# A change to a kernel

A Trainium2 kernel in Tile for eight cores. Each change is traced through the code before it is run; then its result is given, and at the end why.

## The inputs

From the reference program:

~~~python
kernel_name = 'mk_seq_preln_d1_jaxref_r4_bbffd6'
~~~

The reference program's inputs, by name, type and shape, before any split over the cores:

~~~text
L0_attn_hidden_states: bfloat16 [16, 1024, 256]
L0_attn_in_proj_w: bfloat16 [1024, 256]
L0_attn_conv_w: bfloat16 [512, 1, 4]
L0_attn_conv_b: bfloat16 [512]
L0_attn_x_proj_w: bfloat16 [192, 128]
L0_attn_dt_proj_w: bfloat16 [512, 16]
L0_attn_dt_proj_b: bfloat16 [512]
L0_attn_A_log: bfloat16 [512, 16]
L0_attn_Dskip: bfloat16 [512]
L0_attn_out_proj_w: bfloat16 [256, 512]
L0_ffn_w_gate: bfloat16 [704, 256]
L0_ffn_w_up: bfloat16 [704, 256]
L0_ffn_w_down: bfloat16 [256, 704]
~~~

## The kernel

This version passes the check below.

~~~python
import concourse.bass as bass
import concourse.tile as tile
from concourse import mybir
ACT = mybir.ActivationFunctionType
ALU = mybir.AluOpType
AX = mybir.AxisListType
F32 = mybir.dt.float32
BF = mybir.dt.bfloat16
I16 = mybir.dt.int16
I32 = mybir.dt.int32
T = 512
NT = T // 128
NJ = T // 32
NC = 4
H, N, D, DM, FI = 4, 16, 128, 256, 704
EPS = 1e-5
GROUPS = [list(range(8))]
ALL8 = ("core_a", "core_b", "hbm")
def input_shard_spec():
    return {
        "L0_attn_hidden_states": (ALL8, None, None),
        "L0_ffn_w_gate": (ALL8, None),
        "L0_ffn_w_up": (ALL8, None),
        "L0_ffn_w_down": (ALL8, None),
    }
def kernel(tc, ins, outs):
    nc = tc.nc
    V, G, S, PE = nc.vector, nc.gpsimd, nc.scalar, nc.tensor
    hs = ins["L0_attn_hidden_states"]
    out = outs[0]
    with (
        tc.sbuf_pool(name="const", bufs=1) as cp,
        tc.sbuf_pool(name="wload", bufs=1) as wl,
        tc.sbuf_pool(name="big", bufs=2) as big,
        tc.sbuf_pool(name="work", bufs=2) as wk,
        tc.sbuf_pool(name="ssm", bufs=2) as sp,
        tc.psum_pool(name="pmm", bufs=3) as pmm,
        tc.psum_pool(name="pb", bufs=2) as pb,
        tc.psum_pool(name="py", bufs=1) as py,
        tc.tile_pool(name="dram", bufs=2, space=bass.MemoryType.DRAM) as dp,
    ):
        live = [0]
        def take(k):
            while live[0] + k > 3:
                yield
            live[0] += k
        def give(k):
            live[0] -= k
        NG = 4
        def bank_f32(shape):
            return pmm.tile(shape, F32, name="mmf", tag="mm")
        def bank_bf():
            return pmm.tile([128, 1024], BF, name="mm", tag="mm")
        def copy(dst, src):
            S.activation(dst, src, ACT.Copy)
        def load_x(c):
            b, q = divmod(c, 2)
            x = big.tile([128, NT, DM], BF, name="x", tag="x", bufs=3)
            nc.sync.dma_start(out=x[:], in_=hs[b, q * T:(q + 1) * T, :].rearrange("(a p) k -> p a k", p=128))
            return x
        x0 = load_x(0)
        win = sp.tile([128, 8, DM], BF, name="win", tag="s4", bufs=3)
        wsrc = ins["L0_attn_in_proj_w"][:, :].rearrange("(a p) k -> p a k", p=128)
        nc.sync.dma_start(out=win[:, 0:4], in_=wsrc[:, 0:4])
        cw = cp.tile([128, H, 4], BF, name="cw")
        nc.scalar.dma_start(out=cw[:], in_=ins["L0_attn_conv_w"][:, :, :].rearrange("(h p) o k -> p h (o k)", p=128))
        xw = cp.tile([96, 2, 128], BF, name="xw")
        nc.scalar.dma_start(out=xw[:], in_=ins["L0_attn_x_proj_w"][:, :].rearrange("(a p) k -> p a k", p=96))
        dtw = cp.tile([128, H, 16], BF, name="dtw")
        nc.scalar.dma_start(out=dtw[:], in_=ins["L0_attn_dt_proj_w"][:, :].rearrange("(h p) k -> p h k", p=128))
        alog = cp.tile([128, H, N], BF, name="alog")
        nc.scalar.dma_start(out=alog[:], in_=ins["L0_attn_A_log"][:, :].rearrange("(h p) k -> p h k", p=128))
        cb = cp.tile([128, H], BF, name="cb")
        dtb = cp.tile([128, H], BF, name="dtb")
        dsk = cp.tile([128, H], BF, name="dsk")
        with nc.allow_non_contiguous_dma(reason="small per-channel vectors"):
            nc.scalar.dma_start(out=cb[:], in_=ins["L0_attn_conv_b"][:].rearrange("(h p) -> p h", p=128))
            nc.scalar.dma_start(out=dtb[:], in_=ins["L0_attn_dt_proj_b"][:].rearrange("(h p) -> p h", p=128))
            nc.scalar.dma_start(out=dsk[:], in_=ins["L0_attn_Dskip"][:].rearrange("(h p) -> p h", p=128))
        nc.sync.dma_start(out=win[:, 4:8], in_=wsrc[:, 4:8])
        wo = sp.tile([128, 2, 1024], BF, name="wo", tag="cc", bufs=2)
        nc.sync.dma_start(out=wo[:, :, 0:512], in_=ins["L0_attn_out_proj_w"][:, :].rearrange("(a p) k -> p a k", p=128))
        wgu = wl.tile([88, 2, DM], BF, name="wgu")
        nc.sync.dma_start(out=wgu[:, 0, :], in_=ins["L0_ffn_w_gate"][:, :])
        nc.sync.dma_start(out=wgu[:, 1, :], in_=ins["L0_ffn_w_up"][:, :])
        wdn = wl.tile([128, 176], BF, name="wdn")
        nc.sync.dma_start(out=wdn[:], in_=ins["L0_ffn_w_down"][:, :].rearrange("m (s f) -> (m s) f", s=4))
        ident = cp.tile([128, 128], BF, name="ident")
        G.memset(ident[:], 0.0)
        G.affine_select(out=ident[:], in_=ident[:], compare_op=ALU.not_equal, fill=1.0,
                        base=0, pattern=[[-1, 128]], channel_multiplier=1)
        neghalf = cp.tile([128, 8], F32, name="neghalf")
        G.memset(neghalf[:], -0.5)
        zero = sp.tile([128, NG, T], BF, name="zero", tag="s4", bufs=3)
        G.memset(zero[:], 0.0)
        bd_d = [dp.tile([H, 32 * 8208], BF, name=f"bd_d{i}", bufs=1) for i in range(2)]
        def zero_dram():
            for t in bd_d:
                for h in range(H):
                    nc.scalar.dma_start(out=t[h, 0:32 * 8192].rearrange("(p f) -> p f", p=128), in_=zero[:].rearrange("p a b -> p (a b)"))
        def quant_w(dst, src, nb, p, half):
            x3 = src.rearrange("p (b i) -> p b i", i=16)
            sc = wl.tile([128, 16], F32, name="qsc")
            inv = wl.tile([128, 16], F32, name="qinv")
            V.tensor_reduce(sc[0:p, 0:nb], x3, AX.X, ALU.max, apply_absolute_value=True)
            V.tensor_scalar(sc[0:p, 0:nb], sc[0:p, 0:nb], 1.0 / 6.0, 1e-12, ALU.mult, ALU.max)
            V.reciprocal(inv[0:p, 0:nb], sc[0:p, 0:nb])
            V.tensor_scalar(inv[0:p, 0:nb], inv[0:p, 0:nb], 1.0 - 2.0 ** -22, None, ALU.mult)
            v = wl.tile([128, 256], F32, name="qv")
            m = wl.tile([128, 256], F32, name="qm")
            vv, mm = v[0:p, 0:nb * 16], m[0:p, 0:nb * 16]
            v3 = vv.rearrange("p (b i) -> p b i", i=16)
            V.tensor_tensor(v3, x3, inv[0:p, 0:nb].unsqueeze(2).to_broadcast([p, nb, 16]), ALU.mult)
            V.tensor_scalar(mm.bitcast(I32), vv.bitcast(I32), 0x7F800000, None, ALU.bitwise_and)
            V.tensor_scalar(mm, mm, 1.0, 6291456.0, ALU.max, ALU.mult)
            V.tensor_tensor(vv, vv, mm, ALU.add)
            V.tensor_tensor(vv, vv, mm, ALU.subtract)
            if half:
                V.tensor_scalar(sc[0:p, 0:nb], sc[0:p, 0:nb], 0.5, None, ALU.mult)
            V.tensor_tensor(dst.rearrange("p (b i) -> p b i", i=16), v3,
                            sc[0:p, 0:nb].unsqueeze(2).to_broadcast([p, nb, 16]), ALU.mult)
        def quant_a(dst, src, nb, last):
            x3 = src.rearrange("p (b i) -> p b i", i=16)
            x4 = src.rearrange("p (b r j) -> p b r j", r=8, j=2)
            sc = wk.tile([128, 64], F32, name="asc", bufs=3)
            inv = wk.tile([128, 64], F32, name="ainv", bufs=3)
            sc2 = wk.tile([128, 64, 2], BF, name="asc2", bufs=3)
            inv2 = wk.tile([128, 64, 2], BF, name="ainv2", bufs=3)
            V.tensor_reduce(sc[:, 0:nb], x3, AX.X, ALU.max, apply_absolute_value=True)
            yield
            V.tensor_scalar(sc[:, 0:nb], sc[:, 0:nb], 1.0 / 6.0, 1e-12, ALU.mult, ALU.max)
            yield
            V.reciprocal(inv[:, 0:nb], sc[:, 0:nb])
            copy(sc2[:, 0:nb, :], sc[:, 0:nb].unsqueeze(2).to_broadcast([128, nb, 2]))
            yield
            V.tensor_copy(inv2[:, 0:nb, :], inv[:, 0:nb].unsqueeze(2).to_broadcast([128, nb, 2]))
            yield
            v = wk.tile([128, 1024], BF, name="av", bufs=2)
            m = wk.tile([128, 1024], BF, name="am", bufs=2)
            vv, mm = v[:, 0:nb * 16], m[:, 0:nb * 16]
            v4 = vv.rearrange("p (b r j) -> p b r j", r=8, j=2)
            V.tensor_tensor(v4, x4, inv2[:, 0:nb, :].unsqueeze(2).to_broadcast([128, nb, 8, 2]), ALU.mult)
            yield
            V.tensor_scalar(mm.bitcast(I16), vv.bitcast(I16), 0x7F80, None, ALU.bitwise_and)
            yield
            V.tensor_scalar(mm, mm, 1.0, 96.0, ALU.max, ALU.mult)
            yield
            V.tensor_tensor(vv, vv, mm, ALU.add)
            yield
            V.tensor_tensor(vv, vv, mm, ALU.subtract)
            yield
            E = V if last else G
            E.tensor_tensor(dst.rearrange("p (b r j) -> p b r j", r=8, j=2), v4,
                            sc2[:, 0:nb, :].unsqueeze(2).to_broadcast([128, nb, 8, 2]), ALU.mult)
            yield
        aneg = cp.tile([128, H * N], F32, name="aneg")
        wct = cp.tile([128, H, 4, 2, 128], BF, name="wct")
        wzt = cp.tile([128, H, 2, 128], BF, name="wzt")
        xwt = cp.tile([128, 192], BF, name="xwt")
        dtwt = cp.tile([16, H, 128], BF, name="dtwt")
        wot = cp.tile([128, H, 2, 128], BF, name="wot")
        dd = cp.tile([128, H, 128], BF, name="dd")
        def transposes(srcs, parts, dst):
            p = srcs[0].shape[0]
            ps = bank_bf()
            for i, s in enumerate(srcs):
                PE.transpose(ps[0:parts, i * p:(i + 1) * p], s, ident[0:p, 0:p])
            copy(dst, ps[0:parts, 0:len(srcs) * p])
        def prep_conv(h):
            ws = sp.tile([128, 8, DM], BF, name="ws", tag="sc", bufs=2)
            for k in range(4):
                V.tensor_scalar(ws[:, k, :], win[:, h, :], cw[:, h, k:k + 1], None, ALU.mult)
            transposes([ws[:, k, kb * 128:(kb + 1) * 128] for k in range(4) for kb in range(2)], 128,
                       wct[:, h].rearrange("p a b c -> p (a b c)"))
        def layernorm(src, dst):
            st = wk.tile([128, NT, 6], F32, name="lnst")
            mv = wk.tile([128, NT, 2], F32, name="lnmv")
            rs = wk.tile([128, NT], F32, name="lnrs")
            for i in range(NT):
                V.bn_stats(st[:, i, :], src(i))
                if i:
                    V.bn_aggr(mv[:, i - 1, :], st[:, i - 1, :])
                if i % 2:
                    yield
            V.bn_aggr(mv[:, NT - 1, :], st[:, NT - 1, :])
            yield
            V.tensor_scalar(rs[:], mv[:, :, 1], EPS, None, ALU.add)
            yield
            G.tensor_tensor(rs[:], rs[:], neghalf[:, 0:NT], ALU.pow)
            yield
            yield
            yield
            for i in range(NT):
                V.tensor_scalar(dst(i), src(i), mv[:, i, 0:1], rs[:, i:i + 1], ALU.subtract, ALU.mult)
                if i % 2:
                    yield
        xnt_of = {}
        fr = {}
        def g_front(c):
            first = c == 0
            x = x0 if first else load_x(c)
            xn = wk.tile([128, NT, DM], BF, name="xn", bufs=1)
            yield from layernorm(lambda i: x[:, i, :], lambda i: xn[:, i, :])
            if first:
                prep_conv(0)
            xnt = big.tile([128, 2, 3 + T], BF, name="xnt", tag="xnt", bufs=2)
            if c % 2 == 0:
                G.memset(xnt[:, :, 0:3], 0.0)
            else:
                G.tensor_copy(xnt[:, :, 0:3], xnt_of[c - 1][:, :, T:T + 3])
            yield from take(1)
            ps = bank_bf()
            for kb in range(2):
                for i in range(NT):
                    PE.transpose(ps[:, (kb * NT + i) * 128:(kb * NT + i + 1) * 128], xn[:, i, kb * 128:(kb + 1) * 128], ident[:])
            yield
            copy(xnt[:, :, 3:3 + T], ps[:].rearrange("p (a b) -> p a b", a=2))
            give(1)
            xnt_of[c] = xnt
            yield
            xh = big.tile([128, H, T], BF, name="xh", tag="xh", bufs=2)
            zs = big.tile([128, H, T], BF, name="zs", tag="zs", bufs=2)
            delta = big.tile([128, H, T], BF, name="delta", tag="delta", bufs=2)
            bt = big.tile([128, NJ * N], BF, name="bt", tag="bt", bufs=1)
            bd = big.tile([128, NJ, 32, N], BF, name="bd", tag="bd", bufs=2)
            dut = big.tile([128, NJ, 128], BF, name="dut", tag="dut", bufs=2)
            f = fr[c] = dict(x=x, xh=xh, zs=zs, cc={}, delta=delta, bd=bd, dut=dut, yz=[])
            bdd = bd_d[c % 2]
            groups = [[0], [1, 2, 3]] if first else [[0, 1, 2, 3]]
            for gi, grp in enumerate(groups):
                lo, hi = grp[0], grp[-1] + 1
                for h in grp:
                    if first and h:
                        prep_conv(h)
                    yield from take(1)
                    ps = bank_f32([128, 512])
                    for k in range(4):
                        for kb in range(2):
                            PE.matmul(ps[:], wct[:, h, k, kb, :], xnt[:, kb, k:k + 512],
                                      start=(k == 0 and kb == 0), stop=(k == 3 and kb == 1))
                        if k == 1:
                            yield
                    yield
                    S.activation(xh[:, h, :], ps[:], ACT.Identity, bias=cb[:, h:h + 1])
                    give(1)
                if first and gi == 0:
                    transposes([xw[:, a, :] for a in range(2)], 128, xwt[:])
                    transposes([dtw[:, h, :] for h in range(H)], 16, dtwt[:].rearrange("p a b -> p (a b)"))
                if gi == len(groups) - 1:
                    if first:
                        transposes([win[:, 4 + h, kb * 128:(kb + 1) * 128] for h in range(H) for kb in range(2)], 128,
                                   wzt[:].rearrange("p a b c -> p (a b c)"))
                        transposes([wo[:, a, hh * 128:(hh + 1) * 128] for hh in range(H) for a in range(2)], 128,
                                   wot[:].rearrange("p a b c -> p (a b c)"))
                    for h in range(H):
                        yield from take(1)
                        ps = bank_f32([128, 512])
                        for kb in range(2):
                            PE.matmul(ps[:], wzt[:, h, kb, :], xnt[:, kb, 3:515], start=(kb == 0), stop=(kb == 1))
                        yield
                        copy(zs[:, h, :], ps[:])
                        give(1)
                    yield
                S.activation(xh[:, lo:hi, :], xh[:, lo:hi, :], ACT.Silu)
                if gi == len(groups) - 1:
                    S.activation(zs[:], zs[:], ACT.Silu)
                yield
                yield from take(1)
                ps = bank_f32([128, 512])
                for h in grp:
                    for j in range(NJ):
                        PE.matmul(ps[32 * h:32 * h + 32, j * N:(j + 1) * N], xh[:, h, 32 * j:32 * j + 32],
                                  xwt[:, h * 48 + 16:h * 48 + 32], start=True, stop=True)
                    if h % 2:
                        yield
                yield
                for h in (grp if len(grp) == 3 else [None]):
                    r = slice(32 * lo, 32 * hi) if h is None else slice(32 * h, 32 * h + 32)
                    copy(bt[r, :], ps[r, 0:NJ * N])
                give(1)
                for h in grp:
                    nc.sync.dma_start(
                        out=bdd[h, :].rearrange("(t x) -> t x", x=8208)[:, 0:8192].rearrange("t (j y) -> t j y", y=512)[:, :, 0:N],
                        in_=bt[32 * h:32 * h + 32, :].rearrange("p (j n) -> p j n", n=N))
                    nc.sync.dma_start(out=bd[32 * h:32 * h + 32, :, :, :].rearrange("p j t n -> p (j t n)"),
                                      in_=bdd[h, 0:32 * 8192].rearrange("(t x) -> t x", x=8192))
                yield
                dus = {}
                for hp in range(lo, hi, 2):
                    hs2 = [h for h in (hp, hp + 1) if h < hi]
                    dtcs, pts = [], []
                    for h in hs2:
                        yield from take(1)
                        pd = bank_f32([128, 512])
                        PE.matmul(pd[0:48, :], xwt[:, h * 48:h * 48 + 48], xh[:, h, :], start=True, stop=True)
                        yield
                        dtc = wk.tile([48, T], BF, name="dtc", bufs=2)
                        copy(dtc[:], pd[0:48, :])
                        give(1)
                        c_d = dp.tile([16, T], BF, name="c_d", bufs=8)
                        nc.sync.dma_start(out=c_d[:, :], in_=dtc[32:48, :])
                        f["cc"][h] = c_d
                        dtcs.append(dtc)
                        yield
                    yield from take(len(hs2))
                    for h, dtc in zip(hs2, dtcs):
                        pt = bank_f32([128, 512])
                        PE.matmul(pt[:], dtwt[:, h, :], dtc[0:16, :], start=True, stop=True)
                        pts.append(pt)
                    yield
                    for h, pt in zip(hs2, pts):
                        S.activation(delta[:, h, :], pt[:], ACT.Softplus, bias=dtb[:, h:h + 1])
                    give(len(hs2))
                    yield
                    for h in hs2:
                        du = wk.tile([128, T], BF, name="du", bufs=4)
                        E = V if first and gi == 0 else G
                        E.tensor_tensor(du[:], delta[:, h, :], xh[:, h, :], ALU.mult)
                        dus[h] = du
                    yield
                if not (first and gi == 0):
                    yield
                    yield
                for half in range(2):
                    yield from take(1)
                    ps = bank_bf()
                    for h in grp:
                        for jj in range(8):
                            j = half * 8 + jj
                            PE.transpose(ps[32 * h:32 * h + 32, jj * 128:(jj + 1) * 128], dus[h][:, 32 * j:32 * j + 32], ident[:])
                        if h % 2:
                            yield
                    yield
                    for h in (grp if len(grp) == 3 else [None]):
                        r = slice(32 * lo, 32 * hi) if h is None else slice(32 * h, 32 * h + 32)
                        copy(dut[r, half * 8:half * 8 + 8, :].rearrange("p a b -> p (a b)"), ps[r, :])
                    give(1)
                    yield
                if first and gi == 0:
                    yield "go"
        carry = [cp.tile([128, H * N], F32, name=f"carry{b}") for b in range(2)]
        NP = NC * H * N // 2
        LAE, LAF, LAC, LAY = 3, 1, 1, 2
        da_of, bp_of, cc_of, s4_of, sc_of, y_of = {}, {}, {}, {}, {}, {}
        def where(i):
            c, r = divmod(i, H * N)
            h, n = divmod(r, N)
            return c, h, n
        def emit_cc(slot):
            c, h, n = where(slot * NG)
            cc = sp.tile([128, NG, T], BF, name="cc", tag="cc", bufs=2)
            nc.sync.dma_start(out=cc[:], in_=fr[c]["cc"][h][n:n + NG, :].unsqueeze(0).to_broadcast([128, NG, T]))
            cc_of[slot] = cc
        def emit_exp(p):
            c, h, n = where(2 * p)
            da = sp.tile([128, 2, T], F32, name="da", bufs=LAE + 1)
            for k in range(2):
                S.activation(da[:, k, :], fr[c]["delta"][:, h, :], ACT.Exp, scale=aneg[:, h * N + n + k:h * N + n + k + 1])
            da_of[p] = da
        def emit_fill(p):
            c, h, n = where(2 * p)
            bd, dut = fr[c]["bd"], fr[c]["dut"]
            bp = pb.tile([128, 2 * T], F32, name="bp")
            for j in range(NJ):
                PE.matmul(bp[:, 64 * j:64 * j + 64], dut[32 * h:32 * h + 32, j, :], bd[32 * h:32 * h + 32, j, :, n:n + 2],
                          start=True, stop=True)
            bp_of[p] = bp
        def emit_scan(p):
            c, h, n = where(2 * p)
            b, q = divmod(c, 2)
            slot, k = divmod(2 * p, NG)
            if k == 0:
                s4_of[slot] = sp.tile([128, NG, T], BF, name="s4", tag="s4", bufs=3)
            s4 = s4_of[slot]
            da, bp = da_of[p], bp_of[p]
            for kk in range(2):
                hn = h * N + n + kk
                V.tensor_tensor_scan(s4[:, k + kk, :], da[:, kk, :], bp[:].rearrange("p (t k) -> p k t", k=2)[:, kk],
                                     0.0 if q == 0 else carry[b][:, hn:hn + 1], ALU.mult, ALU.add)
                if kk == 0:
                    yield
        def emit_prod(slot):
            c, h, n = where(slot * NG)
            b, q = divmod(c, 2)
            s4 = s4_of.pop(slot)
            if q == 0:
                copy(carry[b][:, h * N + n:h * N + n + NG], s4[:, :, T - 1])
            sc = sp.tile([128, NG, T], BF, name="sc", tag="sc", bufs=2)
            G.tensor_tensor(sc[:], s4[:], cc_of.pop(slot)[:], ALU.mult)
            sc_of[slot] = sc
        def emit_y(slot, k):
            c, h, n = where(slot * NG + k)
            if n == 0:
                y_of[c, h] = py.tile([128, T], F32, name="y")
            y = y_of[c, h]
            PE.matmul(y[:], ident[:], sc_of[slot][:, k, :], start=(n == 0), stop=False)
            if n == N - 1:
                PE.matmul(y[:], dd[:, h, :], fr[c]["xh"][:, h, :], start=False, stop=True)
        def emit_yz(c, h):
            yz = big.tile([128, T], BF, name="yz", tag="yz", bufs=4)
            V.tensor_tensor(yz[:], y_of.pop((c, h))[:], fr[c]["zs"][:, h, :], ALU.mult)
            fr[c]["yz"].append(yz)
        def g_back(c):
            f = fr[c]
            last = c == NC - 1
            x2 = big.tile([128, NT, DM], F32, name="x2", tag="x2", bufs=1)
            for i2 in range(NT // 2):
                yield from take(1)
                ps = bank_f32([128, 2, DM])
                for a in range(2):
                    i = 2 * i2 + a
                    for h in range(H):
                        PE.matmul(ps[:, a, :], f["yz"][h][:, i * 128:(i + 1) * 128], wot[:, h].rearrange("p a b -> p (a b)"),
                                  start=(h == 0), stop=False)
                    PE.matmul(ps[:, a, :], ident[:], f["x"][:, i, :], start=False, stop=True)
                yield
                copy(x2[:, 2 * i2:2 * i2 + 2, :], ps[:])
                give(1)
            yield
            xn2 = wk.tile([128, NT, DM], BF, name="xn2", tag="xnq", bufs=2)
            yield from layernorm(lambda i: x2[:, i, :], lambda i: xn2[:, i, :])
            xq = wk.tile([128, NT, DM], BF, name="xq", tag="xnq", bufs=2)
            yield from quant_a(xq[:].rearrange("p a k -> p (a k)"), xn2[:].rearrange("p a k -> p (a k)"), 64, last)
            yield from take(1)
            ps = bank_bf()
            for kb in range(2):
                for i in range(NT):
                    PE.transpose(ps[:, (kb * NT + i) * 128:(kb * NT + i + 1) * 128], xq[:, i, kb * 128:(kb + 1) * 128], ident[:])
            yield
            xqt = big.tile([128, 2, T], BF, name="xqt", tag="xqt", bufs=1)
            copy(xqt[:].rearrange("p a b -> p (a b)"), ps[:])
            give(1)
            f["x2"], f["xqt"] = x2, xqt
            yield
        wall = cp.tile([128, 8, 608], BF, name="wall")
        def g_weights():
            mine = wl.tile([128, 608], BF, name="mine")
            G.memset(mine[:], 0.0)
            wq = wl.tile([88, 2, DM], BF, name="wq")
            for a in range(2):
                quant_w(wq[:, a, :], wgu[:, a, :], 16, 88, a == 0)
                yield
            wdq = wl.tile([128, 176], BF, name="wdq")
            quant_w(wdq[:], wdn[:], 11, 128, False)
            yield
            yield from take(1)
            ps = bank_bf()
            for a in range(2):
                for kb in range(2):
                    o = (a * 2 + kb) * 88
                    PE.transpose(ps[:, o:o + 88], wq[:, a, kb * 128:(kb + 1) * 128], ident[0:88, 0:88])
            yield
            copy(mine[:, 0:352], ps[:, 0:352])
            give(1)
            yield from take(1)
            ps = bank_bf()
            for fb in range(2):
                PE.transpose(ps[0:88, fb * 128:(fb + 1) * 128], wdq[:, fb * 88:(fb + 1) * 88], ident[:])
            yield
            copy(mine[0:88, 352:608].rearrange("p (s f m) -> p f s m", s=4, f=2),
                 ps[0:88, 0:256].rearrange("p (f m s) -> p f s m", f=2, s=4))
            give(1)
            yield
            yield
            with tc.collective(replica_groups=GROUPS, shared_outs=[wall[:]], sems=1) as cc:
                (recv,) = cc.sems
                inc = cc.remote_dma_broadcast_einops(wall[:], mine[:], remote_sem=recv, repeat="R p f -> S p R f")
                cc.wait_inc(recv, inc, acquire=[wall[:]])
            yield
        def g_ffn(c, i):
            f = fr[c]
            last = c == NC - 1
            b, q = divmod(c, 2)
            hh = wk.tile([128, 2, 352], BF, name="hh", bufs=2)
            def mm(half):
                gp = bank_f32([128, 4, 88])
                up = bank_f32([128, 4, 88])
                for a, ps in ((0, gp), (1, up)):
                    for kb in range(2):
                        o = (a * 2 + kb) * 88
                        PE.matmul(ps[:], f["xqt"][:, kb, i * 128:(i + 1) * 128], wall[:, half * 4:half * 4 + 4, o:o + 88],
                                  start=(kb == 0), stop=(kb == 1))
                return gp, up
            for half in range(2):
                yield from take(2)
                gp, up = mm(half)
                yield
                th = wk.tile([128, 352], F32, name="th", bufs=2)
                ub = wk.tile([128, 352], BF, name="ub", bufs=2)
                S.activation(th[:], gp[:].rearrange("p a b -> p (a b)"), ACT.Tanh)
                copy(ub[:], up[:].rearrange("p a b -> p (a b)"))
                yield
                sg = wk.tile([128, 352], BF, name="sg", bufs=2)
                V.scalar_tensor_tensor(sg[:], th[:], 1.0, gp[:].rearrange("p a b -> p (a b)"), ALU.add, ALU.mult)
                give(2)
                yield
                V.tensor_tensor(hh[:, half, :], sg[:], ub[:], ALU.mult)
            yield
            hq = wk.tile([128, FI], BF, name="hq", bufs=2)
            yield from quant_a(hq[:], hh[:].rearrange("p a b -> p (a b)"), 44, last)
            if not last:
                yield
            yield from take(1)
            ps = bank_bf()
            for k in range(8):
                PE.transpose(ps[0:88, k * 128:(k + 1) * 128], hq[:, k * 88:(k + 1) * 88], ident[:])
            yield
            hqt = wk.tile([88, 8, 128], BF, name="hqt", bufs=2)
            copy(hqt[:].rearrange("p a b -> p (a b)"), ps[0:88, :])
            give(1)
            yield
            yield from take(1)
            ps = bank_f32([128, 8, 32])
            for k in range(8):
                PE.matmul(ps[:], hqt[:, k, :], wall[0:88, :, 352 + k * 32:352 + (k + 1) * 32], start=(k == 0), stop=(k == 7))
            yield
            o = big.tile([128, DM], BF, name="o", tag="o", bufs=2)
            V.tensor_tensor(o[:], ps[:].rearrange("p a b -> p (a b)"), f["x2"][:, i, :], ALU.add)
            give(1)
            yield
            yield
            every = big.tile([128, 8, DM], BF, name="every", tag="every", bufs=2)
            with tc.collective(replica_groups=GROUPS, shared_outs=[every[:]], sems=1) as cc:
                (recv,) = cc.sems
                inc = cc.remote_dma_broadcast_einops(every[:], o[:], remote_sem=recv, repeat="R p f -> S p R f")
                cc.wait_inc(recv, inc, acquire=[every[:]])
            dst = out[:, :, :].rearrange("(r b) (q a p) k -> b q a p r k", b=2, q=2, p=128)[b, q]
            nc.sync.dma_start(out=dst[i], in_=every[:])
            yield
        def run(*gens):
            gens = list(gens)
            while gens:
                for g in list(gens):
                    if next(g, "end") == "end":
                        gens.remove(g)
        ET = mybir.EngineType
        with tc.manual_schedule(engines={ET.PE, ET.Activation, ET.DVE, ET.Pool}):
            zero_dram()
            front = g_front(0)
            while next(front) != "go":
                pass
            S.activation(aneg[:], alog[:].rearrange("p h n -> p (h n)"), ACT.Exp)
            V.tensor_scalar(aneg[:], aneg[:], -1.0, None, ALU.mult)
            for h in range(H):
                V.tensor_scalar(dd[:, h, :], ident[:], dsk[:, h:h + 1], None, ALU.mult)
            for s_ in range(LAC):
                emit_cc(s_)
            for p in range(LAE):
                emit_exp(p)
            for p in range(LAF):
                emit_fill(p)
            PER = H * N // 2
            SL = NG // 2
            active, ffn_wait = [("w", g_weights())], []
            def side(reps):
                if ffn_wait and sum(1 for t, _ in active if t == "f") < 2:
                    active.append(("f", g_ffn(*ffn_wait.pop(0))))
                blocked = bool(ffn_wait) or any(t == "f" for t, _ in active)
                for a in list(active):
                    if a[0] == "b" and blocked:
                        continue
                    for _ in range(reps):
                        if a in active and next(a[1], "end") == "end":
                            active.remove(a)
            def step_front(k):
                nonlocal front
                for _ in range(k):
                    if front is not None and next(front, "end") == "end":
                        front = None
            for p in range(NP + LAY * SL + 1):
                c, pos = divmod(p, PER)
                if pos == 0 and 0 < c + 1 < NC and c > 0:
                    front = g_front(c + 1)
                if c == 0 and front is None and 1 not in xnt_of and pos >= 10:
                    front = g_front(1)
                limit = PER - LAE - 2 if (c > 0 or pos > PER // 2) else 3
                while front is not None and (pos >= PER - LAE - 2 or (c == 0 and 3 <= pos < 10)):
                    step_front(1)
                    side(1)
                if p < NP:
                    if p % SL == 0 and p // SL + LAC < NP // SL:
                        emit_cc(p // SL + LAC)
                    if p + LAF < NP:
                        emit_fill(p + LAF)
                    if p + LAE < NP:
                        emit_exp(p + LAE)
                    for _ in emit_scan(p):
                        step_front(1)
                        side(1)
                ys, yk = divmod(2 * (p - LAY * SL), NG)
                done = None
                if 0 <= ys < NP // SL:
                    emit_y(ys, yk)
                    emit_y(ys, yk + 1)
                    yc, yh, yn = where(ys * NG + yk)
                    if yn == N - 2:
                        done = (yc, yh)
                if p < NP and p % SL == SL - 1:
                    emit_prod(p // SL)
                step_front(1)
                side(2)
                if done is not None:
                    yc, yh = done
                    emit_yz(yc, yh)
                    if yh == H - 1:
                        def seq(yc=yc):
                            yield
                            yield from g_back(yc)
                            ffn_wait.extend((yc, t) for t in range(NT))
                        active.append(("b", seq()))
            while active or ffn_wait:
                side(1)
~~~

## The check

Each version is built for the chip and then run in the instruction-level simulator with its race detector on. The run must end, and the outputs must be finite and agree with the reference within bounds. A version can fail by a data race, a semaphore race, a deadlock, NaN or inf, wrong values, a read of memory that it has not written, or a refusal by the build. The simulator fills memory that was never written with NaN and refuses most reads of bytes that still belong to an earlier tile. Tile gives a tile its slot at its first write; tiles of one tag take their slots in the order in which the code first writes them, while other ready work may be reordered; a deadlock over slots is found when the kernel is built. The race detector takes semaphore waits and drains, with what follows from them, as order. Queue order serves between TensorE's matmuls and transposes, except in the row-tile case below; on another engine it does not order a compute instruction's write after an earlier compute instruction's read, whatever the distance. It also counts as data races, when nothing orders them, two engines on one PSUM bank and 32-partition quadrant, reads included; two matmuls from different row tiles of one tiling mode into one bank and quadrant; and two Pool instructions in which different Q7 cores both read or both write the same 16 partitions, the cores being counted from each operand's start partition. A wait on an engine's compute instruction covers its earlier compute instructions. Most reads of SBUF or PSUM bytes last written under another tensor's name are refused, padding included.

## Change 1, to the kernel above

~~~diff
--- before.py
+++ after.py
@@ -80,7 +80,7 @@
         nc.sync.dma_start(out=win[:, 4:8], in_=wsrc[:, 4:8])
         wo = sp.tile([128, 2, 1024], BF, name="wo", tag="cc", bufs=2)
         nc.sync.dma_start(out=wo[:, :, 0:512], in_=ins["L0_attn_out_proj_w"][:, :].rearrange("(a p) k -> p a k", p=128))
-        wgu = wl.tile([88, 2, DM], BF, name="wgu")
+        wgu = wk.tile([88, 4, DM], BF, name="wgu", tag="xnq", bufs=2)
         nc.sync.dma_start(out=wgu[:, 0, :], in_=ins["L0_ffn_w_gate"][:, :])
         nc.sync.dma_start(out=wgu[:, 1, :], in_=ins["L0_ffn_w_up"][:, :])
         wdn = wl.tile([128, 176], BF, name="wdn")
@@ -97,7 +97,7 @@
         def zero_dram():
             for t in bd_d:
                 for h in range(H):
-                    nc.scalar.dma_start(out=t[h, 0:32 * 8192].rearrange("(p f) -> p f", p=128), in_=zero[:].rearrange("p a b -> p (a b)"))
+                    nc.sync.dma_start(out=t[h, 0:32 * 8192].rearrange("(p f) -> p f", p=128), in_=zero[:].rearrange("p a b -> p (a b)"))
         def quant_w(dst, src, nb, p, half):
             x3 = src.rearrange("p (b i) -> p b i", i=16)
             sc = wl.tile([128, 16], F32, name="qsc")
@@ -106,8 +106,8 @@
             V.tensor_scalar(sc[0:p, 0:nb], sc[0:p, 0:nb], 1.0 / 6.0, 1e-12, ALU.mult, ALU.max)
             V.reciprocal(inv[0:p, 0:nb], sc[0:p, 0:nb])
             V.tensor_scalar(inv[0:p, 0:nb], inv[0:p, 0:nb], 1.0 - 2.0 ** -22, None, ALU.mult)
-            v = wl.tile([128, 256], F32, name="qv")
-            m = wl.tile([128, 256], F32, name="qm")
+            v = wk.tile([128, 512], F32, name="qv", tag="av", bufs=2)
+            m = wk.tile([128, 512], F32, name="qm", tag="am", bufs=2)
             vv, mm = v[0:p, 0:nb * 16], m[0:p, 0:nb * 16]
             v3 = vv.rearrange("p (b i) -> p b i", i=16)
             V.tensor_tensor(v3, x3, inv[0:p, 0:nb].unsqueeze(2).to_broadcast([p, nb, 16]), ALU.mult)
@@ -135,8 +135,8 @@
             yield
             V.tensor_copy(inv2[:, 0:nb, :], inv[:, 0:nb].unsqueeze(2).to_broadcast([128, nb, 2]))
             yield
-            v = wk.tile([128, 1024], BF, name="av", bufs=2)
-            m = wk.tile([128, 1024], BF, name="am", bufs=2)
+            v = wk.tile([128, 1024], BF, name="av", tag="av", bufs=2)
+            m = wk.tile([128, 1024], BF, name="am", tag="am", bufs=2)
             vv, mm = v[:, 0:nb * 16], m[:, 0:nb * 16]
             v4 = vv.rearrange("p (b r j) -> p b r j", r=8, j=2)
             V.tensor_tensor(v4, x4, inv2[:, 0:nb, :].unsqueeze(2).to_broadcast([128, nb, 8, 2]), ALU.mult)
@@ -167,32 +167,45 @@
                 PE.transpose(ps[0:parts, i * p:(i + 1) * p], s, ident[0:p, 0:p])
             copy(dst, ps[0:parts, 0:len(srcs) * p])
         def prep_conv(h):
-            ws = sp.tile([128, 8, DM], BF, name="ws", tag="sc", bufs=2)
+            ws = sp.tile([128, 8, DM], BF, name="ws", tag="sc", bufs=3)
             for k in range(4):
                 V.tensor_scalar(ws[:, k, :], win[:, h, :], cw[:, h, k:k + 1], None, ALU.mult)
             transposes([ws[:, k, kb * 128:(kb + 1) * 128] for k in range(4) for kb in range(2)], 128,
                        wct[:, h].rearrange("p a b c -> p (a b c)"))
-        def layernorm(src, dst):
-            st = wk.tile([128, NT, 6], F32, name="lnst")
-            mv = wk.tile([128, NT, 2], F32, name="lnmv")
-            rs = wk.tile([128, NT], F32, name="lnrs")
-            for i in range(NT):
-                V.bn_stats(st[:, i, :], src(i))
-                if i:
-                    V.bn_aggr(mv[:, i - 1, :], st[:, i - 1, :])
-                if i % 2:
-                    yield
-            V.bn_aggr(mv[:, NT - 1, :], st[:, NT - 1, :])
-            yield
-            V.tensor_scalar(rs[:], mv[:, :, 1], EPS, None, ALU.add)
-            yield
-            G.tensor_tensor(rs[:], rs[:], neghalf[:, 0:NT], ALU.pow)
-            yield
-            yield
-            yield
-            for i in range(NT):
-                V.tensor_scalar(dst(i), src(i), mv[:, i, 0:1], rs[:, i:i + 1], ALU.subtract, ALU.mult)
-                if i % 2:
+        def layernorm(src, dst, on_act, tiles=range(NT)):
+            tiles = list(tiles)
+            nt = len(tiles)
+            st = wk.tile([128, NT, 6], F32, name="lnst", bufs=3)
+            mv = wk.tile([128, NT, 2], F32, name="lnmv", bufs=3)
+            rs = wk.tile([128, NT], F32, name="lnrs", bufs=3)
+            nb = wk.tile([128, NT], F32, name="lnnb", bufs=3)
+            for a, i in enumerate(tiles):
+                V.bn_stats(st[:, a, :], src(i))
+                if a:
+                    V.bn_aggr(mv[:, a - 1, :], st[:, a - 1, :])
+                if a % 2:
+                    yield
+            V.bn_aggr(mv[:, nt - 1, :], st[:, nt - 1, :])
+            yield
+            V.tensor_scalar(rs[:, 0:nt], mv[:, 0:nt, 1], EPS, None, ALU.add)
+            yield
+            G.tensor_tensor(rs[:, 0:nt], rs[:, 0:nt], neghalf[:, 0:nt], ALU.pow)
+            if on_act:
+                G.tensor_tensor(nb[:, 0:nt], mv[:, 0:nt, 0], rs[:, 0:nt], ALU.mult)
+                G.tensor_scalar(nb[:, 0:nt], nb[:, 0:nt], -1.0, None, ALU.mult)
+                for _ in range(5):
+                    yield
+            elif nt == NT:
+                for _ in range(3):
+                    yield
+            else:
+                yield
+            for a, i in enumerate(tiles):
+                if on_act:
+                    S.activation(dst(i), src(i), ACT.Identity, scale=rs[:, a:a + 1], bias=nb[:, a:a + 1])
+                else:
+                    V.tensor_scalar(dst(i), src(i), mv[:, a, 0:1], rs[:, a:a + 1], ALU.subtract, ALU.mult)
+                if a % 2:
                     yield
         xnt_of = {}
         fr = {}
@@ -200,7 +213,7 @@
             first = c == 0
             x = x0 if first else load_x(c)
             xn = wk.tile([128, NT, DM], BF, name="xn", bufs=1)
-            yield from layernorm(lambda i: x[:, i, :], lambda i: xn[:, i, :])
+            yield from layernorm(lambda i: x[:, i, :], lambda i: xn[:, i, :], not first)
             if first:
                 prep_conv(0)
             xnt = big.tile([128, 2, 3 + T], BF, name="xnt", tag="xnt", bufs=2)
@@ -224,9 +237,10 @@
             bt = big.tile([128, NJ * N], BF, name="bt", tag="bt", bufs=1)
             bd = big.tile([128, NJ, 32, N], BF, name="bd", tag="bd", bufs=2)
             dut = big.tile([128, NJ, 128], BF, name="dut", tag="dut", bufs=2)
-            f = fr[c] = dict(x=x, xh=xh, zs=zs, cc={}, delta=delta, bd=bd, dut=dut, yz=[])
+            f = fr[c] = dict(x=x, xh=xh, zs=zs, cc={}, ready=0, delta=delta, bd=bd, dut=dut, yz=[])
             bdd = bd_d[c % 2]
-            groups = [[0], [1, 2, 3]] if first else [[0, 1, 2, 3]]
+            groups = [[0], [1], [2], [3]] if first else [[0, 1], [2, 3]]
+            scratch = cp.tile([128, 2], BF, name="scratch") if first else None
             for gi, grp in enumerate(groups):
                 lo, hi = grp[0], grp[-1] + 1
                 for h in grp:
@@ -241,29 +255,38 @@
                         if k == 1:
                             yield
                     yield
-                    S.activation(xh[:, h, :], ps[:], ACT.Identity, bias=cb[:, h:h + 1])
+                    if first:
+                        S.activation(xh[:, h, :], ps[:], ACT.Silu, bias=cb[:, h:h + 1])
+                    else:
+                        S.activation(xh[:, h, :], ps[:], ACT.Identity, bias=cb[:, h:h + 1])
                     give(1)
                 if first and gi == 0:
+                    S.activation(scratch[:], neghalf[:, 0:2], ACT.Softplus)
                     transposes([xw[:, a, :] for a in range(2)], 128, xwt[:])
                     transposes([dtw[:, h, :] for h in range(H)], 16, dtwt[:].rearrange("p a b -> p (a b)"))
-                if gi == len(groups) - 1:
+                if first and gi == 1:
+                    transposes([win[:, 4 + h, kb * 128:(kb + 1) * 128] for h in range(H) for kb in range(2)], 128,
+                               wzt[:].rearrange("p a b c -> p (a b c)"))
+                    yield
+                    transposes([wo[:, a, hh * 128:(hh + 1) * 128] for hh in range(H) for a in range(2)], 128,
+                               wot[:].rearrange("p a b c -> p (a b c)"))
+                    yield
+                zh = ([], [0, 1], [2, 3], [])[gi] if first else grp
+                for h in zh:
+                    yield from take(1)
+                    ps = bank_f32([128, 512])
+                    for kb in range(2):
+                        PE.matmul(ps[:], wzt[:, h, kb, :], xnt[:, kb, 3:515], start=(kb == 0), stop=(kb == 1))
+                    yield
                     if first:
-                        transposes([win[:, 4 + h, kb * 128:(kb + 1) * 128] for h in range(H) for kb in range(2)], 128,
-                                   wzt[:].rearrange("p a b c -> p (a b c)"))
-                        transposes([wo[:, a, hh * 128:(hh + 1) * 128] for hh in range(H) for a in range(2)], 128,
-                                   wot[:].rearrange("p a b c -> p (a b c)"))
-                    for h in range(H):
-                        yield from take(1)
-                        ps = bank_f32([128, 512])
-                        for kb in range(2):
-                            PE.matmul(ps[:], wzt[:, h, kb, :], xnt[:, kb, 3:515], start=(kb == 0), stop=(kb == 1))
-                        yield
+                        S.activation(zs[:, h, :], ps[:], ACT.Silu)
+                    else:
                         copy(zs[:, h, :], ps[:])
-                        give(1)
-                    yield
-                S.activation(xh[:, lo:hi, :], xh[:, lo:hi, :], ACT.Silu)
-                if gi == len(groups) - 1:
-                    S.activation(zs[:], zs[:], ACT.Silu)
+                    give(1)
+                if not first:
+                    yield
+                    S.activation(xh[:, lo:hi, :], xh[:, lo:hi, :], ACT.Silu)
+                    S.activation(zs[:, lo:hi, :], zs[:, lo:hi, :], ACT.Silu)
                 yield
                 yield from take(1)
                 ps = bank_f32([128, 512])
@@ -274,7 +297,7 @@
                     if h % 2:
                         yield
                 yield
-                for h in (grp if len(grp) == 3 else [None]):
+                for h in [None]:
                     r = slice(32 * lo, 32 * hi) if h is None else slice(32 * h, 32 * h + 32)
                     copy(bt[r, :], ps[r, 0:NJ * N])
                 give(1)
@@ -311,6 +334,8 @@
                     for h, pt in zip(hs2, pts):
                         S.activation(delta[:, h, :], pt[:], ACT.Softplus, bias=dtb[:, h:h + 1])
                     give(len(hs2))
+                    if first and gi == 0:
+                        S.activation(scratch[:], neghalf[:, 0:2], ACT.Exp)
                     yield
                     for h in hs2:
                         du = wk.tile([128, T], BF, name="du", bufs=4)
@@ -331,16 +356,16 @@
                         if h % 2:
                             yield
                     yield
-                    for h in (grp if len(grp) == 3 else [None]):
+                    for h in [None]:
                         r = slice(32 * lo, 32 * hi) if h is None else slice(32 * h, 32 * h + 32)
                         copy(dut[r, half * 8:half * 8 + 8, :].rearrange("p a b -> p (a b)"), ps[r, :])
                     give(1)
                     yield
-                if first and gi == 0:
-                    yield "go"
+                f["ready"] = hi
+                yield "go"
         carry = [cp.tile([128, H * N], F32, name=f"carry{b}") for b in range(2)]
         NP = NC * H * N // 2
-        LAE, LAF, LAC, LAY = 3, 1, 1, 2
+        LAE, LAF, LAC, LAY = 3, 1, 1, 3
         da_of, bp_of, cc_of, s4_of, sc_of, y_of = {}, {}, {}, {}, {}, {}
         def where(i):
             c, r = divmod(i, H * N)
@@ -385,7 +410,7 @@
             s4 = s4_of.pop(slot)
             if q == 0:
                 copy(carry[b][:, h * N + n:h * N + n + NG], s4[:, :, T - 1])
-            sc = sp.tile([128, NG, T], BF, name="sc", tag="sc", bufs=2)
+            sc = sp.tile([128, NG, T], BF, name="sc", tag="sc", bufs=3)
             G.tensor_tensor(sc[:], s4[:], cc_of.pop(slot)[:], ALU.mult)
             sc_of[slot] = sc
         def emit_y(slot, k):
@@ -418,7 +443,7 @@
                 give(1)
             yield
             xn2 = wk.tile([128, NT, DM], BF, name="xn2", tag="xnq", bufs=2)
-            yield from layernorm(lambda i: x2[:, i, :], lambda i: xn2[:, i, :])
+            yield from layernorm(lambda i: x2[:, i, :], lambda i: xn2[:, i, :], True)
             xq = wk.tile([128, NT, DM], BF, name="xq", tag="xnq", bufs=2)
             yield from quant_a(xq[:].rearrange("p a k -> p (a k)"), xn2[:].rearrange("p a k -> p (a k)"), 64, last)
             yield from take(1)
@@ -432,9 +457,39 @@
             give(1)
             f["x2"], f["xqt"] = x2, xqt
             yield
+        tail = {}
+        def g_tail(c, i):
+            f = fr[c]
+            if i == 0:
+                tail["x2"] = f["x2"] = big.tile([128, NT, DM], F32, name="x2", tag="x2", bufs=1)
+                tail["xn2"] = wk.tile([128, NT, DM], BF, name="xn2", tag="xnq", bufs=2)
+                tail["xq"] = wk.tile([128, NT, DM], BF, name="xq", tag="xnq", bufs=2)
+                f["xqt"] = big.tile([128, 2, T], BF, name="xqt", tag="xqt", bufs=1)
+            x2, xn2, xq = tail["x2"], tail["xn2"], tail["xq"]
+            yield from take(1)
+            ps = bank_f32([128, DM])
+            for h in range(H):
+                PE.matmul(ps[:], f["yz"][h][:, i * 128:(i + 1) * 128], wot[:, h].rearrange("p a b -> p (a b)"),
+                          start=(h == 0), stop=False)
+            PE.matmul(ps[:], ident[:], f["x"][:, i, :], start=False, stop=True)
+            yield
+            copy(x2[:, i, :], ps[:])
+            give(1)
+            yield
+            yield from layernorm(lambda j: x2[:, j, :], lambda j: xn2[:, j, :], False, [i])
+            yield from quant_a(xq[:, i, :], xn2[:, i, :], 16, True)
+            yield from take(1)
+            ps = bank_bf()
+            for kb in range(2):
+                PE.transpose(ps[:, kb * 128:(kb + 1) * 128], xq[:, i, kb * 128:(kb + 1) * 128], ident[:])
+            yield
+            copy(f["xqt"][:, :, i * 128:(i + 1) * 128], ps[:, 0:256].rearrange("p (a b) -> p a b", a=2))
+            give(1)
+            yield
+            yield from g_ffn(c, i)
         wall = cp.tile([128, 8, 608], BF, name="wall")
         def g_weights():
-            mine = wl.tile([128, 608], BF, name="mine")
+            mine = wk.tile([128, FI], BF, name="mine", tag="hq", bufs=2)
             G.memset(mine[:], 0.0)
             wq = wl.tile([88, 2, DM], BF, name="wq")
             for a in range(2):
@@ -464,7 +519,7 @@
             yield
             with tc.collective(replica_groups=GROUPS, shared_outs=[wall[:]], sems=1) as cc:
                 (recv,) = cc.sems
-                inc = cc.remote_dma_broadcast_einops(wall[:], mine[:], remote_sem=recv, repeat="R p f -> S p R f")
+                inc = cc.remote_dma_broadcast_einops(wall[:], mine[:, 0:608], remote_sem=recv, repeat="R p f -> S p R f")
                 cc.wait_inc(recv, inc, acquire=[wall[:]])
             yield
         def g_ffn(c, i):
@@ -473,30 +528,33 @@
             b, q = divmod(c, 2)
             hh = wk.tile([128, 2, 352], BF, name="hh", bufs=2)
             def mm(half):
-                gp = bank_f32([128, 4, 88])
-                up = bank_f32([128, 4, 88])
+                if last:
+                    both = pb.tile([128, 2, T], F32, name="bp")
+                    gp, up = both[:, 0, 0:352].rearrange("p (a b) -> p a b", a=4), both[:, 1, 0:352].rearrange("p (a b) -> p a b", a=4)
+                else:
+                    gp, up = bank_f32([128, 4, 88])[:], bank_f32([128, 4, 88])[:]
                 for a, ps in ((0, gp), (1, up)):
                     for kb in range(2):
                         o = (a * 2 + kb) * 88
-                        PE.matmul(ps[:], f["xqt"][:, kb, i * 128:(i + 1) * 128], wall[:, half * 4:half * 4 + 4, o:o + 88],
+                        PE.matmul(ps, f["xqt"][:, kb, i * 128:(i + 1) * 128], wall[:, half * 4:half * 4 + 4, o:o + 88],
                                   start=(kb == 0), stop=(kb == 1))
                 return gp, up
             for half in range(2):
-                yield from take(2)
+                yield from take(0 if last else 2)
                 gp, up = mm(half)
                 yield
                 th = wk.tile([128, 352], F32, name="th", bufs=2)
                 ub = wk.tile([128, 352], BF, name="ub", bufs=2)
-                S.activation(th[:], gp[:].rearrange("p a b -> p (a b)"), ACT.Tanh)
-                copy(ub[:], up[:].rearrange("p a b -> p (a b)"))
+                S.activation(th[:], gp.rearrange("p a b -> p (a b)"), ACT.Tanh)
+                copy(ub[:], up.rearrange("p a b -> p (a b)"))
                 yield
                 sg = wk.tile([128, 352], BF, name="sg", bufs=2)
-                V.scalar_tensor_tensor(sg[:], th[:], 1.0, gp[:].rearrange("p a b -> p (a b)"), ALU.add, ALU.mult)
-                give(2)
+                V.scalar_tensor_tensor(sg[:], th[:], 1.0, gp.rearrange("p a b -> p (a b)"), ALU.add, ALU.mult)
+                give(0 if last else 2)
                 yield
                 V.tensor_tensor(hh[:, half, :], sg[:], ub[:], ALU.mult)
             yield
-            hq = wk.tile([128, FI], BF, name="hq", bufs=2)
+            hq = wk.tile([128, FI], BF, name="hq", tag="hq", bufs=2)
             yield from quant_a(hq[:], hh[:].rearrange("p a b -> p (a b)"), 44, last)
             if not last:
                 yield
@@ -536,11 +594,11 @@
         ET = mybir.EngineType
         with tc.manual_schedule(engines={ET.PE, ET.Activation, ET.DVE, ET.Pool}):
             zero_dram()
-            front = g_front(0)
-            while next(front) != "go":
-                pass
             S.activation(aneg[:], alog[:].rearrange("p h n -> p (h n)"), ACT.Exp)
             V.tensor_scalar(aneg[:], aneg[:], -1.0, None, ALU.mult)
+            fronts = [g_front(0)]
+            while next(fronts[0]) != "go":
+                pass
             for h in range(H):
                 V.tensor_scalar(dd[:, h, :], ident[:], dsk[:, h:h + 1], None, ALU.mult)
             for s_ in range(LAC):
@@ -563,20 +621,20 @@
                         if a in active and next(a[1], "end") == "end":
                             active.remove(a)
             def step_front(k):
-                nonlocal front
                 for _ in range(k):
-                    if front is not None and next(front, "end") == "end":
-                        front = None
+                    if fronts and next(fronts[0], "end") == "end":
+                        fronts.pop(0)
+            def need(p):
+                if p < NP:
+                    c, h, n = where(2 * p)
+                    while c not in fr or fr[c]["ready"] <= h:
+                        step_front(1)
+                        side(1)
             for p in range(NP + LAY * SL + 1):
                 c, pos = divmod(p, PER)
-                if pos == 0 and 0 < c + 1 < NC and c > 0:
-                    front = g_front(c + 1)
-                if c == 0 and front is None and 1 not in xnt_of and pos >= 10:
-                    front = g_front(1)
-                limit = PER - LAE - 2 if (c > 0 or pos > PER // 2) else 3
-                while front is not None and (pos >= PER - LAE - 2 or (c == 0 and 3 <= pos < 10)):
-                    step_front(1)
-                    side(1)
+                if c + 1 < NC and pos == 8:
+                    fronts.append(g_front(c + 1))
+                need(p + LAE + 1)
                 if p < NP:
                     if p % SL == 0 and p // SL + LAC < NP // SL:
                         emit_cc(p // SL + LAC)
@@ -602,7 +660,7 @@
                 if done is not None:
                     yc, yh = done
                     emit_yz(yc, yh)
-                    if yh == H - 1:
+                    if yh == H - 1 and yc < NC - 1:
                         def seq(yc=yc):
                             yield
                             yield from g_back(yc)
@@ -610,3 +668,10 @@
                         active.append(("b", seq()))
             while active or ffn_wait:
                 side(1)
+            tails = [g_tail(NC - 1, i) for i in range(NT)]
+            k = 0
+            while any(t is not None for t in tails):
+                for i in range(NT):
+                    if tails[i] is not None and k >= 5 * i and next(tails[i], "end") == "end":
+                        tails[i] = None
+                k += 1
~~~

### Trace

1. Hunks in order.
- `wgu` moves to `wk`, tag `xnq`, [88, 4, 256].
- `zero_dram` goes from the scalar to the sync queue.
- `qv`/`qm` join tags `av`/`am`.
- `ws` and `sc` (one tag, `sc`) go from 2 to 3 buffers.
- `layernorm` gains an ACT path (`nb`, `bufs=3`) and `tiles`.
- `g_front` now has four groups for chunk 0 and two for the others, with `ready`, `scratch`, a direct Silu, and `wzt`/`wot` built in group 1.
- `LAY` goes from 2 to 3.
- `g_tail` is new; `mine` joins tag `hq`.
- `g_ffn` takes gate/up from `pb` when last.
- The main loop uses `fronts` and `need` in place of running the front to its end at `pos` 3.
- A tail loop is added.

2. Sizes. `wgu` has 4·256·2 = 2048 bytes, as `xn2` has. `qv` has 512·4 = 2048, as `av` has. `mine` is 704·2 = 1408, as `hq` is. The third `sc` buffer adds 4096 bytes. Removed are 1024 (`wgu`), 2·1024 (`qv`, `qm`) and 1216 (`mine`), together 4288. The layernorm tiles add 96 + 32 + 16 + 3·16 = 192, and `scratch` a few bytes. Net growth is about 0 before padding, so no full sum is formed.

3. Does `wgu` read bytes it did not write? Only `wgu[:, 0, :]` and `[:, 1, :]` are loaded, and only `wgu[:, a, :]` with a = 0, 1 is read. `mine` is memset whole and sent as `mine[:, 0:608]`. Both close.

4. Does moving the zero fill break DRAM order? The `bdd` writes from `bt` follow the zero fill on the same DRAM tile, and Tile tracks that dependence whichever queue issues it. The `zero` tile is released when those DMAs land.

5. Group order. `bt` rows 32·lo to 32·hi are now copied as one range: one or two quadrants per group, starting at 0, 32, 64 or 96. Chunk 0 builds `wzt` in group 1, before `zh` = [0, 1] uses it. All of `zs` is written in groups 1 and 2, before the first `emit_yz`. These lines close.

6. Tag `s4`, 3 buffers: `win`, `zero`, then the scan tiles. `win` now lives until `prep_conv(3)`. Slot 0 of the scan takes the third buffer, slot 1 takes that of `zero`, and slot 2 (p = 4) can take slot 0's after `emit_prod(0)` at p = 1. Two buffers rotate while `win` is held, so this tag does not close a cycle. Tag `cc` behaves likewise: `wo` holds one buffer until group 1, and cc slot 1 can reuse cc slot 0's after `emit_prod(0)`.

7. Tag `sc`, 3 buffers, is shared by the products and by `ws`. When is each `ws` written relative to the live products? `emit_prod(s)` is emitted at p = 2s+1. The readers come from `divmod(2 * (p - LAY * SL), NG)` with LAY·SL = 6, so slot s is read at p = 2s+6 (k = 0, 1) and p = 2s+7 (k = 2, 3). A product buffer frees only after the matmuls of p = 2s+7.

8. Live products by trip. After p = 1: {0}. After p = 3: {0, 1}. After p = 5: {0, 1, 2}. At p = 7, `emit_y` finishes slot 0 and `emit_prod(3)` follows with no front step between, giving {1, 2, 3}. From the end of p = 5 on, every point at which the front steps sees three live products. Three buffers are therefore exactly used up by products alone.

9. Front steps per trip: `emit_scan` yields once, giving one `step_front(1)`, and one more follows near the end of the trip, so two per p plus those in `need`. `need(p + 4)` needs h = 1 from p = 4 (2·8 = 16), h = 2 from p = 12 and h = 3 from p = 20.

10. Group 1 of chunk 0 begins with the first step of p = 0. `prep_conv(1)` is written there with no product live, and its PE transposes follow at once. The group has about 24 yields: 2 for conv, 2 after `wzt`/`wot`, 2 for z, 1 before and 3 around the B matmuls and DMA, 5 in the h loop, 2 extra, 6 for the halves and `"go"`. Eight are spent by the end of p = 3, and `need(8)` at p = 4 drives the rest.

11. Group 2 begins at the first step of p = 4. `prep_conv(2)` writes a `ws` there, with {0, 1} live and the third buffer free. Its transposes follow on PE, so `emit_prod(2)` at p = 5 can have the buffer. This closes.

12. Group 2 has about 19 yields (h = 2 is even, so the `if h % 2` yields are skipped). Two per trip over p = 4 to 11 make 16. `need(16)` at p = 12 runs until `f["ready"] = hi` gives 3, and the generator stops at `yield "go"`. The next step, inside `emit_scan(12)`, enters group 3 and emits `prep_conv(3)`.
A miscount of a few yields would not help: the group would have to end before the close of p = 5, with only three or four steps available, since `need` does not ask for h = 2 earlier.

13. State at that point: products emitted are slots 0 to 5 (slot 5 at p = 11), and finished reads cover slots 0 to 2 (slot 2 at p = 10, 11). Live are {3, 4, 5}, so all three buffers are held. The oldest, slot 3, is last read by `emit_y(3, 2)` and `emit_y(3, 3)` at p = 13.

14. Who waits on whom? `V.tensor_scalar(ws[:, k, :], win[:, h, :], ...)` for h = 3 waits for slot 3's last PE matmul. `prep_conv` then emits `transposes([ws[:, k, ...` on PE, which waits for that V write. The matmuls of `emit_y(3, ...)` come later in PE order than those transposes. PE, ACT, DVE and Pool are under `tc.manual_schedule`, so their written order stands. V waits for PE's later matmuls, and PE waits for V: a closed cycle.

15. Could another buffer of the tag free up? `ws` 0 to 2 were already released and their buffers reused. Slots 4 and 5 are read later still, at p = 14 to 17. None is available. Formerly the whole chunk-0 front ran at `pos` 3 with just {0} live, so `prep_conv(1..3)` always had the second buffer; the removed `while` loop had supplied that.

16. Remaining places, briefly. In `g_ffn` for the last chunk, `gp` and `up` are 512-column halves of `both`, each within its own bank, and 352 columns fit. `g_tail` fits `x2` after chunk 2's tiles are done, since `while active or ffn_wait` runs first. In the ACT layernorm, `nb` is written by Pool from SBUF operands only. None of these is met before the cycle.

17. Weighing. The slot cycle on tag `sc` at p = 12 holds on any schedule that keeps the written order of PE and DVE, and it shows up at build. No earlier fault was found. The forecast is a deadlock over slots, found by the build.

Verdict before the run: it deadlocks (chance of passing: 7 in 100).

### Result

The version deadlocked.

~~~text
concourse.bass_interp.DeadlockException: Deadlock detected!
Tile x_3685 (needed by I-3686, InstDMACopy from kernel.py::59) is waiting for a slot of tag 'x' (without tag= or offset=, a tile's tag is its name) of pool 'big' (bufs=3); all of that tag's slots are held by x_120, x_1223, x_2156.
Tile ws_924 (needed by I-925, InstTensorScalarPtr from kernel.py::172) is waiting for a slot of tag 'sc' of pool 'ssm' (bufs=3); all of that tag's slots are held by sc_759, sc_822, sc_887.
Tile cc_999 (needed by I-1000, InstDMACopy from kernel.py::377) is waiting for a slot of tag 'cc' (without tag= or offset=, a tile's tag is its name) of pool 'ssm' (bufs=2); all of that tag's slots are held by cc_826, cc_900.
If the tiles on a line above must be live at the same time, raise bufs= for their tag or give some of them another tag.
Core 0, ins I-926, InstTensorScalarPtr from kernel.py::172 deadlocked waiting for instruction I-925, InstTensorScalarPtr from kernel.py::172 to start in instruction I-926
Core 0, ins I-927, InstTensorScalarPtr from kernel.py::172 deadlocked waiting for instruction I-926, InstTensorScalarPtr from kernel.py::172 to start in instruction I-927
Core 0, ins I-930, InstMatmult from kernel.py::167 deadlocked waiting for instruction I-925, InstTensorScalarPtr from kernel.py::172 to complete in instruction I-930
Core 0, ins I-931, InstMatmult from kernel.py::167 deadlocked waiting for instruction I-925, InstTensorScalarPtr from kernel.py::172 to complete in instruction I-931
Core 0, ins I-931, InstMatmult from kernel.py::167 deadlocked waiting for instruction I-930, InstMatmult from kernel.py::167 to start in instruction I-931
Core 0, ins I-932, InstMatmult from kernel.py::167 deadlocked waiting for instruction I-931, InstMatmult from kernel.py::167 to start in instruction I-932
Core 0, ins I-933, InstMatmult from kernel.py::167 deadlocked waiting for 
~~~

## Trying a fix

Steps 12 to 15 found it: `ws_924` is the `ws` of `prep_conv(3)`, and `sc_759`, `sc_822`, `sc_887` are products 3, 4, 5. The repair must write the last `ws` before products fill tag `sc`; group 1's start has none live and costs no memory.

~~~diff
--- before.py
+++ after.py
@@ -245,6 +245,7 @@
                 lo, hi = grp[0], grp[-1] + 1
                 for h in grp:
-                    if first and h:
-                        prep_conv(h)
+                    if first and h == 1:
+                        for hw in range(1, H):
+                            prep_conv(hw)
                     yield from take(1)
                     ps = bank_f32([128, 512])
~~~

All three remaining `ws` tiles are now written at p = 0, before `emit_prod(0)`, and their transposes follow directly, so tag `sc` later carries products only, for which three buffers suffice. PSUM banks suffice too: the weights generator holds at most one. No memory is added. The remaining risk is a fault hidden so far, in the tails or in `yz` slots if the side work falls behind; the counts there leave a margin. Chance of passing: 77 in 100.

The patched version passed the check.

The pass confirms that no fault stood behind this one in the simulator; the patched version was not run on a chip. It cures the cycle: every `ws` is written and transposed before `emit_prod(0)`. It gives up the spreading of `prep_conv(2)` and `prep_conv(3)` over later trips. "The repair must write the last `ws` before products fill tag `sc`" is too strong: moving `ws` out of that tag would mend it too.

## Why change 1 failed

A tile may wait for a slot only if the read that frees it is not written behind that tile's own first write, or behind anything that waits for that write, on an engine whose order is fixed. This comes from the code's written order under `tc.manual_schedule`, and the message agrees. Before the change the group `[1, 2, 3]` protected these lines: it wrote every `ws` by p = 2. The build stops while ordering instructions, so nothing reaches a chip.

The trace in hindsight. The forecast was right, and by the real cause. Steps 13 and 14 decided it.

Step 15 is right that no buffer frees in time, but false where it says "Formerly the whole chunk-0 front ran at `pos` 3 with just {0} live", and the `while` loop "had supplied that". The old group `[1, 2, 3]` ran its convolutions first, two yields each, so `prep_conv` 1, 2 and 3 came in front steps 1, 3 and 5: at p = 0 and p = 1 with no product live, and at p = 2 with slot 0 live. That grouping protected them, not the loop. The patched version restores early writing of `ws` without that grouping, and its pass bears this out.

To carry over. When a preparation step is spread over later trips of a pipelined loop and shares a slot tag with the loop's own tiles, count the tiles live at the new trip, with the changed lag, and where none is free, check that the read freeing the oldest is not written, on an engine of fixed order, after the first write of the new tile or after anything that waits for it.
